# A change to a kernel

A Trainium2 kernel in Tile. Each change is traced through the code before it is run; then its result is given, and at the end why.

## The inputs

From the reference program:

~~~python
kernel_name = 'mk_adaln_attn_ffn_d2_seqx_r4_74af43'
~~~

The reference program's inputs, by name, type and shape:

~~~text
x: float32 [4, 512, 512]
fside_BxSxS_0: float32 [4, 512, 512]
cond_512: float32 [4, 128]
L0_cond_w: float32 [512]
L0_cond_u: float32 [512]
L0_attn_in_proj_w: float32 [2320, 512]
L0_attn_conv_w: float32 [1280, 4]
L0_attn_conv_b: float32 [1280]
L0_attn_dt_bias: float32 [16]
L0_attn_A_log: float32 [16]
L0_attn_D_skip: float32 [16]
L0_attn_norm_w: float32 [1024]
L0_attn_out_proj_w: float32 [512, 1024]
L0_cond2_w: float32 [512]
L0_cond2_u: float32 [512]
L0_ffn_gate_w: float32 [8, 512]
L0_ffn_gate_b: float32 [8]
L0_ffn_w1: float32 [8, 1024, 512]
L0_ffn_b1: float32 [8, 1024]
L0_ffn_w2: float32 [8, 512, 512]
L0_ffn_b2: float32 [8, 512]
L1_cond_w: float32 [512]
L1_cond_u: float32 [512]
L1_attn_w_q: float32 [512, 2048]
L1_attn_w_kv: float32 [512, 1024]
L1_attn_w_dense: float32 [2048, 512]
L1_cond2_w: float32 [512]
L1_cond2_u: float32 [512]
L1_ffn_gate_w: float32 [1408, 512]
L1_ffn_up_w: float32 [1408, 512]
L1_ffn_down_w: float32 [512, 1408]
L1_ffn_gate_s: float32 [1408]
L1_ffn_up_s: float32 [1408]
L1_ffn_down_s: float32 [512]
~~~

## The kernel

This version passes the check below. Parts that the changes do not touch are left out, as marked.

~~~python
from contextlib import ExitStack
import numpy as np
import concourse.bass as bass
import concourse.tile as tile
from concourse import mybir
from concourse.masks import make_identity
from concourse._compat import with_exitstack
F32 = mybir.dt.float32
F32R = mybir.dt.float32r
I32 = mybir.dt.int32
U32 = mybir.dt.uint32
AF = mybir.ActivationFunctionType
ALU = mybir.AluOpType
AX = mybir.AxisListType
PSUM = bass.MemoryType.PSUM
DRAM = bass.MemoryType.DRAM
P = 128
B, T, C = 4, 512, 512
NC = C // P
NT = T // P
DI, DS, NH, HD, KC = 1024, 128, 16, 64, 4
CONV = DI + 2 * DS
NCV = CONV // P
NDI = DI // P
ZW = 256
NZ = DI // ZW
E, I = 8, 512
NI = I // P
CAP = B * T
BLK = 256
NBLK = 2 * B * T // BLK + E - 1
LIKELY = 20
DUMP = E * CAP
ROWS_MOE = DUMP + BLK
W1W = NC * 2 * P
WEW = W1W + C
ALPHA = 1.702
HEADS, GROUPS, KVC = 16, 4, 128
HPG = HEADS // GROUPS
SCALE = KVC ** -0.5
MASKED = -1.0e30
INTER = 1408
NFF = INTER // P
RECIP_SCALE = -float(np.log(2.0)) / 2**23
RECIP_BIAS = float(np.log(2.0)) * (127.0 - 0.0430)
_COLS = [
# ... lines 47 to 59 left out
_COL = {}
# ... lines 61 to 64 left out
NCOLS = _n
_ROWS = [("dt_bias", NH), ("A_log", NH)]
_ROW = {}
# ... lines 68 to 71 left out
NROWS = _n
@with_exitstack
def block_kernel(ctx: ExitStack, tc: tile.TileContext, a: dict, out: bass.AP):
    nc = tc.nc
    const = ctx.enter_context(tc.tile_pool(name="const", bufs=1))
    dram = ctx.enter_context(tc.tile_pool(name="dram", bufs=1, space=DRAM))
    def banks(stack, name, **tags):
        assert sum(tags.values()) <= 8
        pool = stack.enter_context(
            tc.tile_pool(name=name, bufs=1, space=PSUM, reuse_waits="tile")
        )
        return lambda tag, name: pool.tile([P, 512], F32, tag=tag, name=name, bufs=tags[tag])
    def put_hi(eng, hi, src):
        if eng == "a":
            nc.scalar.copy(hi, src)
        elif eng == "v":
            nc.vector.tensor_copy(hi, src)
        else:
            nc.gpsimd.tensor_scalar(hi, src, 1.0, 1.0, ALU.mult, ALU.mult)
    def put_lo(eng, lo, src, hi):
        e = nc.vector if eng == "v" else nc.gpsimd
        e.tensor_tensor(lo, src, hi.bitcast(F32), ALU.subtract)
    def mm3(o, lhs, rhs, start, stop):
        nc.tensor.matmul(o, lhsT=lhs[1], rhs=rhs[0], start=start, stop=False)
        nc.tensor.matmul(o, lhsT=lhs[0], rhs=rhs[1], start=False, stop=False)
        nc.tensor.matmul(o, lhsT=lhs[0], rhs=rhs[0], start=False, stop=stop)
    cols = const.tile([P, NCOLS], F32, name="cols")
    nc.sync.dma_start(out=cols, in_=a["cols"])
    rows = const.tile([P, NROWS], F32, name="rows")
    nc.scalar.dma_start(out=rows, in_=a["rows"].partition_broadcast(P))
    def col(name, i=0, n=1):
        lo = _COL[name][0] + i
        return cols[:, lo : lo + n]
    def row(name):
        lo, hi = _ROW[name]
        return rows[:, lo:hi]
    ident = const.tile([P, P], F32, name="ident")
    make_identity(nc, ident)
    ones = const.tile([P, P], F32, name="ones")
    nc.gpsimd.memset(ones, 1.0)
    def triangle(name, op, step):
        t = const.tile([P, P], F32, name=name)
        nc.gpsimd.affine_select(out=t, in_=ones, compare_op=op, fill=0.0, base=0,
                                pattern=[[step, P]], channel_multiplier=-step)
        return t
# ... lines 117 to 119 left out
    th = const.tile([P, B], F32, name="tf")
# ... lines 121 to 124 left out
    tf_dec = const.tile([P, B], F32, name="tf_dec")
    nc.vector.tensor_scalar(tf_dec, th, 0.25, 0.75, ALU.mult, ALU.add)
    v = const.tile([P, B], F32, name="c_sq")
    nc.vector.tensor_scalar(v, th, 0.05, 0.45, ALU.mult, ALU.add)
    c_log = const.tile([P, B], F32, name="c_log")
    nc.vector.tensor_scalar(c_log, v, 1.115, RECIP_BIAS - 0.9026, ALU.mult, ALU.add)
    c_inv = const.tile([P, B], F32, name="c_inv")
    c_two = const.tile([P, B], F32, name="c_two")
    c = const.tile([P, B], F32, name="c_one")
    nc.vector.tensor_scalar(c, v, 0.746, 0.3355, ALU.mult, ALU.add)
    for _ in range(3):
# ... lines 136 to 141 left out
    ew = const.tile([P, 4 * NC], F32, name="ew")
    nc.scalar.activation(ew, col("wkv_w", 0, 4 * NC), AF.Exp)
    nc.scalar.activation(ew, ew, AF.Exp, scale=-1.0)
    decay = const.tile([P, 4 * NC, B], F32, name="decay")
# ... lines 146 to 151 left out
    d_half = const.tile([P, NDI], F32, name="d_half")
    nc.vector.tensor_scalar(d_half, col("d_skip", 0, NDI), 0.5, None, ALU.mult)
    n_half = const.tile([P, NDI], F32, name="n_half")
    nc.vector.tensor_scalar(n_half, col("norm_w", 0, NDI), 0.5, None, ALU.mult)
    gs_half = const.tile([P, 2, NFF], F32, name="gs_half")
    nc.vector.tensor_scalar(gs_half[:, 0, :], col("gate_s", 0, NFF), 0.5, None, ALU.mult)
    nc.vector.tensor_tensor(gs_half[:, 1, :], gs_half[:, 0, :], col("up_s", 0, NFF), ALU.mult)
    negA = const.tile([P, NH], F32, name="negA")
    nc.scalar.activation(negA, row("A_log"), AF.Exp)
    nc.vector.tensor_scalar(negA, negA, -1.0, None, ALU.mult)
    def scratch(name, shape):
        return dram.tile(shape, F32, name=name)
# ... lines 164 to 170 left out
    tokd = dram.tile([ROWS_MOE, 1], U32, name="tokd")
    ysd = scratch("ysd", [NBLK * BLK, C])
    late = {}
    keep = ctx.enter_context(tc.tile_pool(name="moe_keep", bufs=1, reuse_waits="tile"))
    early = ctx.enter_context(ExitStack())
    wk = early.enter_context(tc.tile_pool(name="wkv", bufs=1, reuse_waits="tile"))
    class Row:
        pass
    def gate_unit(ls, b, cc, tiles, add=nc.gpsimd):
        n = len(ls)
        kt = tiles("kt")
        nc.sync.dma_start(out=kt, in_=a["fT"][cc * P : (cc + 1) * P, b, :])
        def weights(name, u):
            e = tiles(name)
            if u is None:
                nc.vector.tensor_scalar(e[:, 1, :], kt, 30.0, None, ALU.min)
            else:
                nc.vector.tensor_scalar(e[:, 1, :], kt, u, 30.0, ALU.add, ALU.min)
            nc.scalar.activation(e[:, 0, :], e[:, 1, :], AF.Exp)
            nc.gpsimd.tensor_tensor(e[:, 1, :], e[:, 0, :], kt, ALU.mult)
            return e
        ek = weights("ek", None)
        f = tiles("wf")
        r = tiles("wr")
        for i, l in enumerate(ls):
            lc = l * NC + cc
            d1 = decay[:, lc, b : b + 1]
            db = d1.to_broadcast([P, T])
            eu = weights("eu", col("wkv_u", lc))
            for j in range(2):
                e = ek[:, j, :]
                nc.vector.tensor_tensor_scan(f[:, j, i, :], db, e, 0.0, ALU.mult, ALU.add)
                yield
                nc.vector.tensor_tensor_scan(r[:, j, ::-1], db, e[:, ::-1], 0.0, ALU.mult, ALU.add)
                nc.vector.scalar_tensor_tensor(
                    f[:, j, i, : T - 1], r[:, j, 1:], d1, f[:, j, i, : T - 1], ALU.mult, ALU.add
                )
                add.tensor_tensor(f[:, j, i, :], f[:, j, i, :], eu[:, j, :], ALU.add)
                yield
        den, num, q = f[:, 0, :n, :], f[:, 1, :n, :], r[:, :n, :]
        nc.vector.tensor_scalar(den, den, 1e-8, None, ALU.max)
        nc.scalar.activation(
            q, den.bitcast(I32), AF.Exp, scale=RECIP_SCALE, bias=c_log[:, b : b + 1]
        )
        nc.gpsimd.tensor_tensor(den, den, q, ALU.mult)
        yield
        nc.gpsimd.tensor_tensor(num, num, q, ALU.mult)
        nc.scalar.activation(q, den, AF.Square, scale=c_inv[:, b : b + 1], bias=1.0)
        nc.scalar.activation(q, q, AF.Square, bias=0.5)
        yield
        nc.vector.scalar_tensor_tensor(
            num, den, c_two[:, b : b + 1], num, ALU.subtract, ALU.mult
        )
        for i, l in enumerate(ls):
            g = tiles("g")
            nc.vector.scalar_tensor_tensor(g, r[:, i, :], 0.75, f[:, 1, i, :], ALU.add, ALU.mult)
            nc.sync.dma_start(out=gd[l, b][:, cc, :], in_=g)
            ready.add((l, b, cc))
    def wkv_tiles(name):
        if name in ("kt", "g"):
            return wk.tile([P, T], F32, tag=name, name=name, bufs=2)
        shape = [P, 2, 2, T] if name == "wf" else [P, 2, T]
        return wk.tile(shape, F32, tag=name, name=name)
    todo = [((1,), 0, cc) for cc in range(NC)]
    todo += [((0, 1), b, cc) for b in range(1, B) for cc in range(NC)]
    todo += [((2, 3), b, cc) for b in range(B) for cc in range(NC)]
    LATE = 2 * NC
    LAG = -200
    unit = None
    ready = set()
    def step(n, left=0, tiles=wkv_tiles):
        nonlocal unit
        while n and (unit or len(todo) > left):
            if unit is None:
                unit = gate_unit(*todo.pop(0), tiles)
            with tc.high_priority(offset=LAG):
                over = next(unit, unit) is unit
            if over:
                unit = None
            else:
                n -= 1
    def need(l, b, ccs):
        while not all((l, b, cc) in ready for cc in ccs):
            step(1)
    def load_gate(pool, l, b, cc, bufs=2):
        need(l, b, (cc,))
        g = pool.tile([P, T], F32, tag="gl", name="gl", bufs=bufs)
        nc.sync.dma_start(out=g, in_=gd[l, b][:, cc, :])
        return g
    def gated(th, x, g):
        nc.scalar.activation(th, x, AF.Tanh, scale=-0.5)
        nc.vector.scalar_tensor_tensor(th, th, 1.0, g, ALU.subtract, ALU.mult)
        return th
    def two_silu(o, x):
        nc.scalar.activation(o, x, AF.Tanh, scale=0.5)
        nc.vector.scalar_tensor_tensor(o, o, 1.0, x, ALU.add, ALU.mult)
    picks = keep.tile([P, B, NT, 2, E], F32, name="picks")
    w12 = keep.tile([P, B, NT, 2], F32, name="w12")
    rows_of = keep.tile([P, B, NT, 2], F32, name="rows_of")
    slots = keep.tile([P, B, NT, 2], U32, name="slots")
    first_row = keep.tile([P, E], F32, name="first_row")
# ... lines 272 to 274 left out
    with ExitStack() as ph:
        wp = ph.enter_context(tc.tile_pool(name="ssm_w", bufs=1, reuse_waits="tile"))
        sm = ph.enter_context(tc.tile_pool(name="ssm", bufs=1, reuse_waits="tile"))
        bank = banks(ph, "ps_ssm", inp=2, seg=2, tp=2, acc=2)
        b1s = wp.tile([P, E, 3, NI], F32, name="b1s")
# ... lines 280 to 284 left out
        zero = wp.tile([P, ROWS_MOE // P], U32, name="zero")
        nc.gpsimd.memset(zero, 0)
        nothing = wp.tile([P, C], F32, name="nothing")
        nc.gpsimd.memset(nothing, 0.0)
        for i in range(LIKELY * BLK // P, NBLK * BLK // P):
            nc.sync.dma_start(out=ysd[i * P : (i + 1) * P, :], in_=nothing)
        nc.sync.dma_start(out=tokd.rearrange("(p n) o -> p (n o)", p=P), in_=zero)
        tid = wp.tile([P, B * NT], U32, name="tid")
        nc.gpsimd.iota(tid, pattern=[[P, B * NT]], base=0, channel_multiplier=1)
        gw = wp.tile([P, NC, E], F32, name="gw")
        nc.sync.dma_start(out=gw, in_=a["gate_wT"])
        skip = wp.tile([P, NDI, P], F32, name="skip")
        for j in range(NDI):
            nc.gpsimd.tensor_scalar(skip[:, j, :], ident, d_half[:, j : j + 1], 1.0, ALU.mult, ALU.mult)
        before = wp.tile([P, E, E], F32, name="before")
# ... lines 300 to 302 left out
        def raw_split(hl, src, n, eng_hi, eng_lo):
            if n <= T:
                raw = sm.tile([P, T], F32, tag="st", name="raw", bufs=3)[:, :n]
            else:
                raw = sm.tile([P, NDI, P], F32, tag="yT", name="raw")
                raw = raw.rearrange("p k c -> p (k c)")
            nc.sync.dma_start(out=raw, in_=src)
            put_hi(eng_hi, hl[:, 0, :], raw)
            put_lo(eng_lo, hl[:, 1, :], raw, hl[:, 0, :])
        wdt = wp.tile([P, 2, NC * NH], F32R, name="wdt")
        raw_split(wdt, a["wdt"], NC * NH, "a", "v")
        early_w = {}
        def conv_weights(b, m):
            if (b, m) in early_w:
                return early_w.pop((b, m))
            w = wp.tile([P, 2, NC * P], F32R, tag="wx", name="wx", bufs=3)
            if b == 0:
                raw_split(w, a["wx"][m], NC * P, "a", "g")
                nc.sync.dma_start(out=wxd[m].rearrange("p a k c -> p a (k c)"), in_=w.bitcast(F32))
            else:
                nc.sync.dma_start(out=w.bitcast(F32), in_=wxd[m].rearrange("p a k c -> p a (k c)"))
            return w.rearrange("p a (k c) -> p a k c", c=P)
        for m in (NDI, NDI + 1):
            early_w[0, m] = conv_weights(0, m)
        def first_tiles(odd):
            def tile_of(pool, tag, n, bufs=1):
                t = pool.tile([P, n, T], F32, tag=tag, name=tag, bufs=bufs)
                return t
            t = tile_of(sm, "zs", 4, 2) if odd else tile_of(wk, "wf", 4)
            def tiles(name):
                if name == "wf":
                    return t[:, 2:].unsqueeze(2)
                if name == "wr":
                    return t[:, :2]
                if name in ("kt", "g"):
                    return wkv_tiles(name)
                if odd:
                    return tile_of(wk, "wr", 2) if name == "ek" else tile_of(sm, "y", 2, 2)
                return tile_of(wk, name, 2)
# ... lines 342 to 345 left out
        def z_weights(b, j, t2):
            w = wp.tile([P, 2, NC * ZW], F32R, tag="wz", name="wz", bufs=2)
            if b == 0 and t2 == 0:
                raw_split(w, a["wz"][j], NC * ZW, "a", "v")
                nc.sync.dma_start(out=wzd[j].rearrange("p a k c -> p a (k c)"), in_=w.bitcast(F32))
            else:
                nc.sync.dma_start(out=w.bitcast(F32), in_=wzd[j].rearrange("p a k c -> p a (k c)"))
            return w.rearrange("p a (k c) -> p a k c", c=ZW)
        def out_weights(fresh, k2):
            w = wp.tile([P, 2, C], F32, tag="wo", name="wo", bufs=3)
            if fresh:
                nc.sync.dma_start(out=w, in_=a["wo"][:, k2 * 2 : k2 * 2 + 2, :])
                for k in range(2):
                    nc.scalar.activation(
                        w[:, k, :], w[:, k, :], AF.Copy, scale=n_half[:, k2 * 2 + k : k2 * 2 + k + 1]
                    )
                nc.sync.dma_start(out=wod[k2], in_=w)
            else:
                nc.sync.dma_start(out=w, in_=wod[k2])
            return w
        def time_steps(h):
# ... lines 367 to 371 left out
            dtT = sm.tile([NH, T], F32, tag="rowsT", name="dtT")
# ... lines 373 to 379 left out
            def small(name):
                return sm.tile([P, n], F32, tag=name, name=name)
# ... lines 382 to 403 left out
            dt = sm.tile([P, NT, NH], F32, tag="dt", name="dt", bufs=2)
# ... lines 405 to 407 left out
            dA = sm.tile([P, NT, NH], F32, tag="dA", name="dA", bufs=2)
# ... lines 409 to 413 left out
        def conv_chunk(h, b, m):
            w = conv_weights(b, m)
            pc = bank("inp", "pc")
            for k in range(NC):
                mm3(pc, (w[:, 0, k, :], w[:, 1, k, :]), (h[:, 0, k, :], h[:, 1, k, :]),
                    k == 0, k == NC - 1)
            acc = sm.tile([P, T], F32, tag="cv", name="cv", bufs=1)
            nc.scalar.activation(
                acc, pc, AF.Identity, bias=col("conv_b", m), scale=col("conv_w", m * KC + KC - 1)
            )
            for s in range(1, KC):
                nc.vector.scalar_tensor_tensor(
                    acc[:, s:],
                    pc[:, : T - s],
                    col("conv_w", m * KC + KC - 1 - s),
# ... lines 429 to 433 left out
            res = sm.tile([P, T], F32, tag=tag, name=f"xc{m}", bufs=bufs)
            two_silu(res, acc)
            return res
        def z_gates(h, b, t2, zs):
            for j in range(NZ):
                w = z_weights(b, j, t2)
                pz = bank("inp", "pz").rearrange("p (t c) -> p t c", c=ZW)
                for i in range(2):
                    tok = slice((t2 * 2 + i) * P, (t2 * 2 + i + 1) * P)
                    for k in range(NC):
                        mm3(pz[:, i, :], (h[:, 0, k, tok], h[:, 1, k, tok]),
                            (w[:, 0, k, :], w[:, 1, k, :]), k == 0, k == NC - 1)
                two_silu(zs[:, :, j * ZW : (j + 1) * ZW], pz)
                yield
        def heads(ap16, hh):
            return ap16[:, hh * 8 : (hh + 1) * 8].unsqueeze(2).to_broadcast([P, 8, HD])
        def split(ap512):
            return ap512.rearrange("p (h d) -> p h d", d=HD)
        def route(b, t, xs):
# ... lines 453 to 455 left out
            gl = sm.tile([P, NC, P], F32, tag="gt1", name="gt1")
            nc.sync.dma_start(out=gl, in_=gd[1, b][:, :, tok])
            h1 = sm.tile([P, NC, P], F32, tag="h1", name="h1")
# ... lines 459 to 464 left out
            lgT = sm.tile([E, P], F32, tag="lgT", name="lgT")
# ... lines 466 to 469 left out
            hr = sm.tile([P, C], F32, tag="gt1", name="hr")
# ... lines 471 to 473 left out
            def small(name, shape, dt=F32):
                return sm.tile([P, *shape], dt, tag=name, name=name)
# ... lines 476 to 499 left out
            after = keep.tile([P, E], F32, tag="base", name="base", bufs=2)
# ... lines 501 to 508 left out
            slot = sm.tile([P, 2], U32, tag="slot", name="slot", bufs=2)
# ... lines 510 to 525 left out
        def project(b, v):
            h = sm.tile([P, 2, NC, T], F32R, tag="h", name="h")
            for cc in range(NC):
                xg = sm.tile([P, T], F32, tag="xg", name="xg", bufs=2)
# ... lines 530 to 541 left out
            v.zs = [sm.tile([P, 2, DI], F32, tag="zs", name="zs", bufs=2)]
# ... lines 543 to 549 left out
            v.zs.append(sm.tile([P, 2, DI], F32, tag="zs", name="zs", bufs=2))
            yield from z_gates(h, b, 1, v.zs[1])
        def tile_in(v, t):
# ... lines 553 to 558 left out
            v.ex = sm.tile([P, 3, NH], F32, tag="ex", name="ex", bufs=2)
# ... lines 560 to 563 left out
            v.cb = sm.tile([P, P], F32, tag="cb", name="cb", bufs=2)
            nc.vector.tensor_tensor(v.cb, pcb[:, :P], tri_le, ALU.mult)
            v.bt = sm.tile([P, P], F32, tag="bt", name="bt", bufs=2)
            nc.scalar.copy(v.bt, pcb[:, P : 2 * P])
            v.y = sm.tile([P, DI], F32, tag="y", name="y", bufs=2)
            v.ss = sm.tile([P, 2], F32, tag="ss", name="ss", bufs=2)
            v.xdt, v.xdd = [], []
            for hh in range(2):
# ... lines 572 to 576 left out
                xdt = sm.tile([P, 512], F32, tag="xdt", name="xdt", bufs=3)
                nc.vector.tensor_tensor(split(xdt), split(pxt), heads(v.dt[:, t, :], hh), ALU.mult)
                v.xdt.append(xdt)
                if t < NT - 1:
                    xdd = sm.tile([P, 512], F32, tag="xdd", name="xdd", bufs=2)
# ... lines 582 to 585 left out
        def tile_half(v, t, hh):
# ... lines 587 to 596 left out
            for q in range(2):
                h0 = hh * 8 + q * 4
                r = sm.tile([P, 4, P], F32, tag="r", name="r", bufs=2)
# ... lines 600 to 607 left out
                lm = sm.tile([P, 4, P], F32, tag="lm", name="lm", bufs=3)
# ... lines 609 to 618 left out
            if not first:
                pyo = bank("acc", "pyo")
                nc.tensor.matmul(pyo, lhsT=v.Cc[:, tok], rhs=v.st[hh], start=True, stop=True)
                yo = sm.tile([P, 512], F32, tag="tmp", name="yo", bufs=2)
# ... lines 623 to 627 left out
            if not last:
                pst = bank("acc", "pst")
                nc.tensor.matmul(pst, lhsT=v.bt, rhs=v.xdd[hh], start=True, stop=True)
                st = sm.tile([P, 512], F32, tag="st", name="st", bufs=3)
# ... lines 632 to 639 left out
            sq = sm.tile([P, 512], F32, tag="tmp", name="sq", bufs=2)
            nc.scalar.activation(sq, y, AF.Square, accum_out=v.ss[:, hh : hh + 1])
        def tile_out(b, t, y, ss):
            tok = slice(t * P, (t + 1) * P)
            v = sm.tile([P, 3], F32, tag="rs", name="rs", bufs=2)
# ... lines 645 to 655 left out
            yT = sm.tile([P, NDI, P], F32, tag="yT", name="yT")
# ... lines 657 to 676 left out
            xs = sm.tile([P, NC, P], F32, tag="xs", name="xs")
# ... lines 678 to 681 left out
        PLAN = ((1, 0, 1, 2), (1, 1, 1, 3), (2, 1, 2, 2), (0, 2, 3, 1))
        START = (0,) * 13 + (1,) * 10
        RATE = ((4, 4, 4, 4), (1, 1, 1, 1), (1, 2, 2, 3), (0, 0, 0, 0))
        def advance(parts, n):
            for _ in range(n):
                next(parts, None)
        v = Row()
        parts = project(0, v)
        for i in range(23):
            advance(parts, 1)
            step(START[i])
        done = None
        for b in range(B):
            v.st = [None, None]
            for t in range(NT):
                def on(i):
                    step(RATE[b][i], 16)
                    if b + 1 < B or t == 0:
                        advance(parts, PLAN[t][i])
                if t == 1:
                    ahead = Row()
                    parts = project(b + 1, ahead)
                tile_in(v, t)
                on(0)
# ... lines 706 to 715 left out
    tab = keep.tile([P, 3, NBLK], I32, name="tab")
    with ExitStack() as ph:
        sm = ph.enter_context(tc.tile_pool(name="tab", bufs=1, reuse_waits="tile"))
        def small(name, shape):
            return sm.tile([P, *shape], F32, name=name)
# ... lines 721 to 725 left out
        full = small("full", [E, CAP // BLK])
# ... lines 727 to 775 left out
    with ExitStack() as ph:
        wp = ph.enter_context(tc.tile_pool(name="moe_w", bufs=1, reuse_waits="tile"))
        sm = ph.enter_context(tc.tile_pool(name="moe", bufs=2, reuse_waits="tile"))
        bank = banks(ph, "ps_moe", tp=2, gl=2, acc=4)
        def block_in(i):
            v = Row()
            v.i = i
            v.e = nc.sync.value_load(tab[0:1, 0, i : i + 1], min_val=0, max_val=E - 1)
            r0 = nc.sync.value_load(tab[0:1, 1, i : i + 1], min_val=0, max_val=DUMP)
            tok = sm.tile([P, 2], U32, tag="tok", name="tok")
            nc.sync.dma_start(
                out=tok, in_=tokd[bass.ds(r0, BLK), :].rearrange("(n p) o -> p (n o)", p=P)
            )
            hr = sm.tile([P, 2, C], F32, tag="hr", name="hr")
            for n in range(2):
                nc.gpsimd.indirect_dma_start(
                    out=hr[:, n, :], out_offset=None, in_=hsd,
                    in_offset=bass.IndirectOffsetOnAxis(ap=tok[:, n : n + 1], axis=0),
                )
            v.b1 = sm.tile([P, 3, NI], F32, tag="b1", name="b1")
            nc.sync.dma_start(
                out=v.b1.rearrange("p g j -> p (g j)"),
                in_=b1d[bass.ds(v.e, 1)].rearrange("o p f -> p (o f)"),
            )
            v.b2 = sm.tile([P, C], F32, tag="b2", name="b2", bufs=3)
            nc.sync.dma_start(out=v.b2, in_=a["b2"][bass.ds(v.e, 1), :].to_broadcast([P, C]))
            v.hT = sm.tile([P, 2, NC, BLK], F32R, tag="hT", name="hT")
            for k2 in range(NC // 2):
                pt = bank("tp", "pht")
                for k in range(2):
                    for n in range(2):
                        c0 = (k2 * 2 + k) * P
                        nc.tensor.transpose(
                            pt[:, (k * 2 + n) * P : (k * 2 + n + 1) * P], hr[:, n, c0 : c0 + P], ident
                        )
                ptv = pt.rearrange("p (k t) -> p k t", t=BLK)
                ks = slice(k2 * 2, k2 * 2 + 2)
                put_hi("a", v.hT[:, 0, ks, :], ptv)
                put_lo("v", v.hT[:, 1, ks, :], ptv, v.hT[:, 0, ks, :])
            return v
        def load_weights(v, j):
            raw = wp.tile([P, WEW], F32, tag="wraw", name="wraw", bufs=4)
            nc.sync.dma_start(
                out=raw, in_=a["we"][bass.ds(v.e, 1), j].rearrange("o p f -> p (o f)")
            )
            w = wp.tile([P, 2, WEW], F32R, tag="whl", name="whl", bufs=8)
            put_hi("a", w[:, 0, :], raw)
            put_lo("g" if j == NI - 1 else "v", w[:, 1, :], raw, w[:, 0, :])
            return w
        def first_product(v, j, w):
# ... lines 826 to 831 left out
            th = sm.tile([P, BLK], F32, tag="th", name="th")
# ... lines 833 to 835 left out
            sg = sm.tile([P, BLK], F32, tag="sg", name="sg")
# ... lines 837 to 841 left out
            y = sm.tile([P, 2, BLK], F32R, tag="y", name="y", bufs=4)
# ... lines 843 to 845 left out
        def second_product(v, j, y, w2):
            if j == 0:
                v.po = [bank("acc", "po") for _ in range(2)]
            for n in range(2):
                ts = slice(n * P, (n + 1) * P)
                mm3(v.po[n], (y[:, 0, ts], y[:, 1, ts]), (w2[:, 0, :], w2[:, 1, :]),
                    j == 0, j == NI - 1)
            if j == NI - 1:
                ot = sm.tile([P, 2, C], F32, tag="ot", name="ot")
                for n in range(2):
                    nc.vector.scalar_tensor_tensor(
                        ot[:, n, :], v.po[n], 0.5, v.b2, ALU.mult, ALU.add
                    )
                rows = ysd[v.i * BLK : (v.i + 1) * BLK, :]
                nc.gpsimd.dma_start(out=rows.rearrange("(n p) c -> p n c", p=P), in_=ot)
        def blocks(first, last):
            v = block_in(first)
            ws = [load_weights(v, j) for j in range(3)]
            behind = []
            for i in range(first, last + 1):
                for j in range(NI):
                    if j == 0 and i < last:
                        ahead = block_in(i + 1)
                    if j == 0:
                        ws.append(load_weights(v, NI - 1))
                    elif i < last:
                        ws.append(load_weights(ahead, j - 1))
                    now = first_product(v, j, ws.pop(0))
                    behind.append(now)
                    if len(behind) > 2:
                        second_product(*behind.pop(0))
                    step(1, LATE)
                v = ahead if i < last else None
            for late_one in behind:
                second_product(*late_one)
        blocks(0, LIKELY - 1)
        used = nc.values_load(tab[0:1, 2, LIKELY : LIKELY + 1], min_val=0, max_val=E)
        with tc.If(used < E):
            blocks(LIKELY, NBLK - 1)
    early.close()
    with ExitStack() as ph:
        wa = ph.enter_context(tc.tile_pool(name="att_w", bufs=2, reuse_waits="tile"))
        sm = ph.enter_context(tc.tile_pool(name="att", bufs=2, reuse_waits="tile"))
        mask = wa.tile([P, P], F32, name="mask", bufs=1)
        nc.gpsimd.memset(mask, 0.0)
        nc.gpsimd.affine_select(out=mask, in_=mask, compare_op=ALU.is_ge, fill=MASKED, base=0,
                                pattern=[[-1, P]], channel_multiplier=1)
        def weights(name, i):
            tag, bufs = ("wd", HPG + 1) if name == "wd" else ("w4", 6)
            w = wa.tile([P, 2, 512], F32R, tag=tag, name=name, bufs=bufs)
            if (name, i) in late:
                nc.sync.dma_start(out=w.bitcast(F32), in_=late[name, i])
            else:
                late[name, i] = scratch(f"{name}d_{i}", [P, 2, 512])
                raw = wa.tile([P, 512], F32, tag="raw", name="raw", bufs=2)
                nc.sync.dma_start(out=raw, in_=a[name][i])
                put_hi("a", w[:, 0, :], raw)
                put_lo("v" if name in ("fg", "fu") else "g", w[:, 1, :], raw, w[:, 0, :])
                nc.sync.dma_start(out=late[name, i], in_=w.bitcast(F32))
            return w
        def combine(b, bank):
            x = sm.tile([P, NC, T], F32, tag="x", name="x")
            nc.sync.dma_start(out=x, in_=x1d[b])
            for t in range(NT):
                ys = []
                for i in range(2):
                    y = sm.tile([P, C], F32, tag=f"yg{i}", name=f"yg{i}")
# ... lines 913 to 930 left out
        def gate(l, b, x):
            h = sm.tile([P, 2, NC, T], F32R, tag="h", name="h")
            for cc in range(NC):
                th = sm.tile([P, T], F32, tag="th", name="th")
                hf = gated(th, x[:, cc, :], load_gate(sm, l, b, cc))
                put_hi("a", h[:, 0, cc, :], hf)
                put_lo("v", h[:, 1, cc, :], hf, h[:, 0, cc, :])
            return h
        def keys_values(h, bank):
            kT = sm.tile([P, GROUPS, 2, T], F32R, tag="kT", name="kT", bufs=1)
            for g in range(GROUPS):
                w = weights("wk", g).rearrange("p a (k c) -> p a k c", c=KVC)
                pk = bank("q", "pk")
                for k in range(NC):
                    mm3(pk, (w[:, 0, k, :], w[:, 1, k, :]), (h[:, 0, k, :], h[:, 1, k, :]),
                        k == 0, k == NC - 1)
                put_hi("a", kT[:, g, 0, :], pk)
                put_lo("v", kT[:, g, 1, :], pk, kT[:, g, 0, :])
            v = sm.tile([P, NT, 2, GROUPS * KVC], F32R, tag="v", name="v", bufs=1)
            w = [weights("wv", k) for k in range(NC)]
            for t in range(NT):
                tok = slice(t * P, (t + 1) * P)
                pv = bank("q", "pv")
                for k in range(NC):
                    mm3(pv, (h[:, 0, k, tok], h[:, 1, k, tok]), (w[k][:, 0, :], w[k][:, 1, :]),
                        k == 0, k == NC - 1)
                put_hi("a", v[:, t, 0, :], pv)
                put_lo("v", v[:, t, 1, :], pv, v[:, t, 0, :])
            return kT, v
        def attend(x, h, kT, v, bank, between):
            def queries(i):
                o = Row()
                o.g = i // HPG
                wq = weights("wq", i).rearrange("p a (k c) -> p a k c", c=KVC)
                o.wd = weights("wd", i)
                pq = bank("q", "pq")
                for k in range(NC):
                    mm3(pq, (wq[:, 0, k, :], wq[:, 1, k, :]), (h[:, 0, k, :], h[:, 1, k, :]),
                        k == 0, k == NC - 1)
                o.q = sm.tile([P, 2, T], F32R, tag="q", name="q")
                nc.scalar.mul(o.q[:, 0, :], pq, SCALE)
                nc.vector.scalar_tensor_tensor(
                    o.q[:, 1, :], pq, SCALE, o.q[:, 0, :].bitcast(F32), ALU.mult, ALU.subtract
                )
                return o
            def probabilities(o, qi):
# ... lines 977 to 982 left out
                nmax = sm.tile([P, 1], F32, tag="nmax", name="nmax", bufs=4)
                nc.vector.tensor_reduce(nmax, psc[:, :n], AX.X, ALU.max, negate=True)
                pr = sm.tile([P, T], F32, tag="pr", name="pr", bufs=PR)
                rsum = sm.tile([P, 1], F32, tag="rsum", name="rsum", bufs=4)
# ... lines 987 to 1003 left out
            def context(o):
                pctx = bank("acc", "pctx")
                gs = slice(o.g * KVC, (o.g + 1) * KVC)
                for kj in range(NT):
                    at = (0, 4, 7, 9, 10)[kj : kj + 2]
                    mm3(pctx[:, kj * P :], (v[:, kj, 0, gs], v[:, kj, 1, gs]),
                        (o.pT[:, 0, at[0] : at[1], :], o.pT[:, 1, at[0] : at[1], :]),
                        kj == 0, kj == NT - 1)
                o.cx = sm.tile([P, 2, T], F32R, tag="cx", name="cx", bufs=HPG + 1)
                put_hi("a", o.cx[:, 0, :], pctx)
                put_lo("v", o.cx[:, 1, :], pctx, o.cx[:, 0, :])
            def dense(os, m):
                ms = slice(m * P, (m + 1) * P)
                po = bank("acc", "pd")
                for i, o in enumerate(os):
                    mm3(po, (o.wd[:, 0, ms], o.wd[:, 1, ms]), (o.cx[:, 0, :], o.cx[:, 1, :]),
                        i == 0, i == HPG - 1)
                nc.vector.tensor_tensor(x[:, m, :], x[:, m, :], po, ALU.add)
            os = [queries(0)]
            for i in range(HEADS + 1):
                prs = []
                if i < HEADS:
                    o = os[i]
                    o.pT = sm.tile([P, 2, NT * (NT + 1) // 2, P], F32R, tag="pT", name="pT")
# ... lines 1028 to 1031 left out
                if i:
                    context(os[i - 1])
                for qi, pr in enumerate(prs):
                    transposed(o, qi, pr)
                if i and i % HPG == 0:
                    for m in range(NC):
                        dense(os[i - HPG : i], m)
                if i == 2 * HPG:
                    between()
        PR = 4
        spare = []
        def att_tiles(name):
            if name in ("kt", "g"):
                return sm.tile([P, T], F32, tag="pr", name=name, bufs=PR)
            if name == "eu":
                return sm.tile([P, 2, T], F32, tag="q", name=name)
            if name == "wr":
                return spare.pop()
            t = sm.tile([P, 2, NT * (NT + 1) // 2, P], F32, tag="pT", name=name)
            t = t.rearrange("p a n q -> p (a n q)")[:, : 4 * T]
            t = t.rearrange("p (a b t) -> p a b t", a=2, b=2)
            if name == "wf":
                return t
            spare.append(t[:, 1])
            return t[:, 0]
        def feed_forward(b, x, h, bank):
            po = [bank("out", "pfo") for _ in range(NC)]
            def inner(i):
                pgu = [bank("gu", "pfg"), bank("gu", "pfu")]
                for g, name in enumerate(("fg", "fu")):
                    w = weights(name, i).rearrange("p a (k c) -> p a k c", c=P)
                    for k in range(NC):
                        mm3(pgu[g], (w[:, 0, k, :], w[:, 1, k, :]),
                            (h[:, 0, k, :], h[:, 1, k, :]), k == 0, k == NC - 1)
                w = weights("fd", i)
                hf = sm.tile([P, T], F32, tag="th", name="hf")
                nc.scalar.activation(hf, pgu[0], AF.Tanh, scale=gs_half[:, 0, i : i + 1])
                nc.vector.scalar_tensor_tensor(hf, hf, 1.0, pgu[0], ALU.add, ALU.mult)
                nc.vector.scalar_tensor_tensor(
                    hf, pgu[1], gs_half[:, 1, i : i + 1], hf, ALU.mult, ALU.mult
                )
                hd = sm.tile([P, 2, T], F32R, tag="cx", name="hd", bufs=HPG + 1)
                put_hi("a", hd[:, 0, :], hf)
                put_lo("v", hd[:, 1, :], hf, hd[:, 0, :])
                return i, w, hd
            def outer(i, w, hd):
                for m in range(NC):
                    c0 = m * P
                    mm3(po[m], (w[:, 0, c0 : c0 + P], w[:, 1, c0 : c0 + P]),
                        (hd[:, 0, :], hd[:, 1, :]), i == 0, i == NFF - 1)
            behind = None
            for i in range(NFF):
                now = inner(i)
                if behind:
                    outer(*behind)
                behind = now
                if b < 2:
                    step(4, (1 - b) * NC, att_tiles)
            outer(*behind)
            for m in range(NC):
                ot = sm.tile([P, T], F32, tag="th", name="ot")
                nc.vector.scalar_tensor_tensor(
                    ot, po[m], col("down_s", m), x[:, m, :], ALU.mult, ALU.add
                )
                nc.sync.dma_start(out=out[m * P : (m + 1) * P, b, :], in_=ot)
        nxt = {}
        def prepare_row(b, bank):
            if b < B:
                x = combine(b, bank)
                nxt[b] = x, gate(2, b, x)
        for b in range(B):
            with ExitStack() as pa:
                bank = banks(pa, f"ps_att{b}", q=2, sc=2, tp=2, acc=2)
                if b == 0:
                    prepare_row(0, bank)
                    kv = keys_values(nxt[0][1], bank)
                x, h = nxt.pop(b)
                attend(x, h, *kv, bank, lambda: prepare_row(b + 1, bank))
                h = gate(3, b, x)
                if b + 1 < B:
                    kv = keys_values(nxt[b + 1][1], bank)
            with ExitStack() as pf:
                feed_forward(b, x, h, banks(pf, f"ps_ff{b}", gu=4, out=4))
def _lay_out(n):
    def chunks(v):
        return np.asarray(v).reshape(-1, P).T
    def by_in(w, m):
        w = np.asarray(w)
        k = w.shape[1] // P
        return w.reshape(-1, m, k, P).transpose(0, 3, 2, 1).reshape(-1, P, k * m)
    wkv = ("L0_cond", "L0_cond2", "L1_cond", "L1_cond2")
    w1, b1 = np.asarray(n["L0_ffn_w1"]), np.asarray(n["L0_ffn_b1"])
    w2 = np.asarray(n["L0_ffn_w2"])
    inp = np.asarray(n["L0_attn_in_proj_w"])
    def pad(v):
        v = np.asarray(v).reshape(-1, 1)
        return np.concatenate([v, np.zeros((P - len(v), 1), v.dtype)])
    w1c = w1.reshape(E, NI, P, 2, NC, P).transpose(0, 1, 5, 4, 3, 2).reshape(E, NI, P, W1W)
    w2c = w2.reshape(E, C, NI, P).transpose(0, 2, 3, 1)
    cols = {
        "wkv_w": np.concatenate([chunks(n[f"{c}_w"]) for c in wkv], 1),
        "wkv_u": np.concatenate([chunks(n[f"{c}_u"]) for c in wkv], 1),
        "condT": np.asarray(n["cond_512"]).T,
        "conv_w": np.asarray(n["L0_attn_conv_w"]).reshape(NCV, P, KC).transpose(1, 0, 2).reshape(P, -1),
        "conv_b": chunks(n["L0_attn_conv_b"]),
        "norm_w": chunks(n["L0_attn_norm_w"]),
        "d_skip": chunks(np.repeat(np.asarray(n["L0_attn_D_skip"]), HD)),
        "b1": b1.reshape(E, NI, P, 2).transpose(2, 0, 3, 1).reshape(P, -1),
        "gate_b": pad(n["L0_ffn_gate_b"]),
        "gate_s": chunks(n["L1_ffn_gate_s"]),
        "up_s": chunks(n["L1_ffn_up_s"]),
        "down_s": chunks(n["L1_ffn_down_s"]),
    }
    rows = {
        "dt_bias": n["L0_attn_dt_bias"],
        "A_log": n["L0_attn_A_log"],
    }
    wq = np.asarray(n["L1_attn_w_q"]).reshape(NC, P, HEADS, KVC).transpose(2, 1, 0, 3)
    wkv_ = np.asarray(n["L1_attn_w_kv"]).reshape(NC, P, 2, GROUPS, KVC)
    wd = np.asarray(n["L1_attn_w_dense"]).reshape(HEADS, P, C)
    got = {
        "cols": np.concatenate([cols[k] for k, _ in _COLS], 1),
        "rows": np.concatenate([np.asarray(rows[k]) for k, _ in _ROWS]),
        "xT": np.asarray(n["x"]).transpose(2, 0, 1),
        "fT": np.asarray(n["fside_BxSxS_0"]).transpose(2, 0, 1),
        "wx": by_in(inp[DI : DI + CONV], P),
        "wz": by_in(inp[:DI], ZW),
        "wdt": by_in(inp[DI + CONV :], NH)[0],
        "wo": np.asarray(n["L0_attn_out_proj_w"]).T.reshape(NDI, P, C).transpose(1, 0, 2),
        "gate_wT": np.asarray(n["L0_ffn_gate_w"]).T.reshape(NC, P, E).transpose(1, 0, 2),
        "we": np.concatenate([w1c, w2c], 3),
        "b2": n["L0_ffn_b2"],
        "wk": wkv_[:, :, 0].transpose(2, 1, 0, 3).reshape(GROUPS, P, -1),
        "wv": wkv_[:, :, 1].reshape(NC, P, -1),
        "wq": wq.reshape(HEADS, P, -1),
        "wd": wd,
        "fg": by_in(n["L1_ffn_gate_w"], P),
        "fu": by_in(n["L1_ffn_up_w"], P),
        "fd": np.asarray(n["L1_ffn_down_w"]).T.reshape(NFF, P, C),
    }
    return {k: np.ascontiguousarray(v) for k, v in got.items()}
def kernel(**inputs):
# ... lines 1174 to 1177 left out
    for name, v in _lay_out(inputs).items():
        arrays[f"in_{name}"] = v
        aps[name] = nc.dram_tensor(
            f"in_{name}", v.shape, mybir.dt.from_np(v.dtype), kind="ExternalInput"
        ).ap()
    out = nc.dram_tensor("out_0", (C, B, T), F32, kind="ExternalOutput").ap()
# ... lines 1184 to 1188 left out
~~~

## The check

Each version is built for the chip and then run in the instruction-level simulator with its race detector on. The run must end, and the outputs must be finite and agree with the reference within bounds. A version can fail by a data race, a semaphore race, a deadlock, NaN or inf, wrong values, a read of memory that it has not written, or a refusal by the build. The simulator fills memory that was never written with NaN and refuses most reads of bytes that still belong to an earlier tile. Tile gives a tile its slot at its first write; tiles of one tag take their slots in the order in which the code first writes them, while other ready work may be reordered; a deadlock over slots is found when the kernel is built.

## Change 1, to the kernel above

~~~diff
--- before.py
+++ after.py
@@ -1,4 +1,4 @@
-from contextlib import ExitStack
+from contextlib import ExitStack, contextmanager
 import numpy as np
 import concourse.bass as bass
 import concourse.tile as tile
@@ -83,14 +83,19 @@
         return lambda tag, name: pool.tile([P, 512], F32, tag=tag, name=name, bufs=tags[tag])
     def put_hi(eng, hi, src):
         if eng == "a":
-            nc.scalar.copy(hi, src)
-        elif eng == "v":
-            nc.vector.tensor_copy(hi, src)
-        else:
-            nc.gpsimd.tensor_scalar(hi, src, 1.0, 1.0, ALU.mult, ALU.mult)
+            return nc.scalar.copy(hi, src)
+        if eng == "v":
+            return nc.vector.tensor_copy(hi, src)
+        return nc.gpsimd.tensor_scalar(hi, src, 1.0, 1.0, ALU.mult, ALU.mult)
     def put_lo(eng, lo, src, hi):
         e = nc.vector if eng == "v" else nc.gpsimd
-        e.tensor_tensor(lo, src, hi.bitcast(F32), ALU.subtract)
+        return e.tensor_tensor(lo, src, hi.bitcast(F32), ALU.subtract)
+    @contextmanager
+    def behind_all(instructions):
+        with ExitStack() as es:
+            for i in instructions:
+                es.enter_context(tc.issue_after(i.ins))
+            yield
     def mm3(o, lhs, rhs, start, stop):
         nc.tensor.matmul(o, lhsT=lhs[1], rhs=rhs[0], start=start, stop=False)
         nc.tensor.matmul(o, lhsT=lhs[0], rhs=rhs[1], start=False, stop=False)
@@ -234,7 +239,8 @@
     todo = [((1,), 0, cc) for cc in range(NC)]
     todo += [((0, 1), b, cc) for b in range(1, B) for cc in range(NC)]
     todo += [((2, 3), b, cc) for b in range(B) for cc in range(NC)]
-    LATE = 2 * NC
+    LEFT = 4 * NC
+    LATE = NC
     LAG = -200
     unit = None
     ready = set()
@@ -284,7 +290,7 @@
         nc.sync.dma_start(out=b1d.rearrange("e p f -> p e f"), in_=b1s.rearrange("p e g j -> p e (g j)"))
         zero = wp.tile([P, ROWS_MOE // P], U32, name="zero")
         nc.gpsimd.memset(zero, 0)
-        nothing = wp.tile([P, C], F32, name="nothing")
+        nothing = sm.tile([P, T], F32, tag="xdt", name="nothing", bufs=3)
         nc.gpsimd.memset(nothing, 0.0)
         for i in range(LIKELY * BLK // P, NBLK * BLK // P):
             nc.sync.dma_start(out=ysd[i * P : (i + 1) * P, :], in_=nothing)
@@ -417,7 +423,7 @@
             for k in range(NC):
                 mm3(pc, (w[:, 0, k, :], w[:, 1, k, :]), (h[:, 0, k, :], h[:, 1, k, :]),
                     k == 0, k == NC - 1)
-            acc = sm.tile([P, T], F32, tag="cv", name="cv", bufs=1)
+            acc = sm.tile([P, T], F32, tag="cv", name="cv", bufs=2)
             nc.scalar.activation(
                 acc, pc, AF.Identity, bias=col("conv_b", m), scale=col("conv_w", m * KC + KC - 1)
             )
@@ -695,7 +701,7 @@
             v.st = [None, None]
             for t in range(NT):
                 def on(i):
-                    step(RATE[b][i], 16)
+                    step(RATE[b][i], LEFT)
                     if b + 1 < B or t == 0:
                         advance(parts, PLAN[t][i])
                 if t == 1:
@@ -788,7 +794,7 @@
             )
             hr = sm.tile([P, 2, C], F32, tag="hr", name="hr")
             for n in range(2):
-                nc.gpsimd.indirect_dma_start(
+                gathered = nc.gpsimd.indirect_dma_start(
                     out=hr[:, n, :], out_offset=None, in_=hsd,
                     in_offset=bass.IndirectOffsetOnAxis(ap=tok[:, n : n + 1], axis=0),
                 )
@@ -810,8 +816,9 @@
                         )
                 ptv = pt.rearrange("p (k t) -> p k t", t=BLK)
                 ks = slice(k2 * 2, k2 * 2 + 2)
-                put_hi("a", v.hT[:, 0, ks, :], ptv)
-                put_lo("v", v.hT[:, 1, ks, :], ptv, v.hT[:, 0, ks, :])
+                hi = put_hi("a", v.hT[:, 0, ks, :], ptv)
+                lo = put_lo("v", v.hT[:, 1, ks, :], ptv, v.hT[:, 0, ks, :])
+            v.begun = gathered, hi, lo
             return v
         def load_weights(v, j):
             raw = wp.tile([P, WEW], F32, tag="wraw", name="wraw", bufs=4)
@@ -858,7 +865,7 @@
                     )
                 rows = ysd[v.i * BLK : (v.i + 1) * BLK, :]
                 nc.gpsimd.dma_start(out=rows.rearrange("(n p) c -> p n c", p=P), in_=ot)
-        def blocks(first, last):
+        def blocks(first, last, gates):
             v = block_in(first)
             ws = [load_weights(v, j) for j in range(3)]
             behind = []
@@ -874,14 +881,21 @@
                     behind.append(now)
                     if len(behind) > 2:
                         second_product(*behind.pop(0))
+                    if gates:
+                        if i == 0 and j == 0:
+                            begun = v.begun
+                        with behind_all(begun):
+                            step(1 + j % 2, LATE)
+                v = ahead if i < last else None
+            if gates:
+                while unit or len(todo) > LATE:
                     step(1, LATE)
-                v = ahead if i < last else None
             for late_one in behind:
                 second_product(*late_one)
-        blocks(0, LIKELY - 1)
+        blocks(0, LIKELY - 1, True)
         used = nc.values_load(tab[0:1, 2, LIKELY : LIKELY + 1], min_val=0, max_val=E)
         with tc.If(used < E):
-            blocks(LIKELY, NBLK - 1)
+            blocks(LIKELY, NBLK - 1, False)
     early.close()
     with ExitStack() as ph:
         wa = ph.enter_context(tc.tile_pool(name="att_w", bufs=2, reuse_waits="tile"))
@@ -890,7 +904,10 @@
         nc.gpsimd.memset(mask, 0.0)
         nc.gpsimd.affine_select(out=mask, in_=mask, compare_op=ALU.is_ge, fill=MASKED, base=0,
                                 pattern=[[-1, P]], channel_multiplier=1)
+        fetched = {}
         def weights(name, i):
+            if (name, i) in fetched:
+                return fetched.pop((name, i))
             tag, bufs = ("wd", HPG + 1) if name == "wd" else ("w4", 6)
             w = wa.tile([P, 2, 512], F32R, tag=tag, name=name, bufs=bufs)
             if (name, i) in late:
@@ -957,7 +974,9 @@
                 put_hi("a", v[:, t, 0, :], pv)
                 put_lo("v", v[:, t, 1, :], pv, v[:, t, 0, :])
             return kT, v
-        def attend(x, h, kT, v, bank, between):
+        full = None
+        def attend(b, x, h, kT, v, bank, between):
+            nonlocal full
             def queries(i):
                 o = Row()
                 o.g = i // HPG
@@ -1038,7 +1057,12 @@
                         dense(os[i - HPG : i], m)
                 if i == 2 * HPG:
                     between()
+                inspect(3)
+                if b == 0 and i == 12:
+                    full = any_lo(bank)
         PR = 4
+        HOST = (2, 2, 0, 0)
+        FFLAG = 100
         spare = []
         def att_tiles(name):
             if name in ("kt", "g"):
@@ -1054,16 +1078,56 @@
                 return t
             spare.append(t[:, 1])
             return t[:, 0]
-        def feed_forward(b, x, h, bank):
+        bits = wa.tile([P, 256], U32, name="bits", bufs=1)
+        nc.gpsimd.memset(bits, 0)
+        unseen = [(name, i) for i in range(NFF) for name in ("fg", "fu", "fd")]
+        def inspect(n):
+            for _ in range(n):
+                if unseen:
+                    name, i = unseen.pop()
+                    raw = sm.tile([P, T], F32, tag="yg1", name="seen")
+                    nc.sync.dma_start(out=raw, in_=a[name][i])
+                    for k in range(2):
+                        nc.vector.tensor_tensor(
+                            bits, bits, raw[:, k * 256 : (k + 1) * 256].bitcast(U32), ALU.bitwise_or
+                        )
+        def any_lo(bank):
+            nc.vector.tensor_scalar(bits, bits, 0xFFFF, None, ALU.bitwise_and)
+            low = sm.tile([P, 256], F32, tag="th", name="low")
+            nc.vector.tensor_copy(low, bits)
+            most = sm.tile([P, 1], F32, tag="nmax", name="most", bufs=4)
+            nc.vector.tensor_reduce(most, low, AX.X, ALU.max)
+            total = bank("q", "total")
+            nc.tensor.matmul(total[:, :1], lhsT=ones, rhs=most, start=True, stop=True)
+            flag = wa.tile([P, 1], I32, name="flag", bufs=1)
+            nc.vector.tensor_scalar(flag, total[:, :1], 1.0, None, ALU.min)
+            return nc.values_load(flag[0:1, 0:1], min_val=0, max_val=1)
+        def feed_forward(b, x, h, bank, plain, units):
             po = [bank("out", "pfo") for _ in range(NC)]
+            def weights_of(name, i):
+                w = wa.tile([P, 2, 512], F32R, tag="w4", name=name, bufs=6)
+                if plain:
+                    nc.sync.dma_start(out=w[:, 0, :].bitcast(F32), in_=a[name][i])
+                else:
+                    raw = wa.tile([P, 512], F32, tag="raw", name="raw", bufs=2)
+                    nc.sync.dma_start(out=raw, in_=a[name][i])
+                    put_hi("a", w[:, 0, :], raw)
+                    put_lo("g", w[:, 1, :], raw, w[:, 0, :])
+                return w
+            def mm(o, w, cs, r, start, stop):
+                if plain:
+                    nc.tensor.matmul(o, lhsT=w[:, 0, cs], rhs=r[1], start=start, stop=False)
+                    nc.tensor.matmul(o, lhsT=w[:, 0, cs], rhs=r[0], start=False, stop=stop)
+                else:
+                    mm3(o, (w[:, 0, cs], w[:, 1, cs]), r, start, stop)
             def inner(i):
                 pgu = [bank("gu", "pfg"), bank("gu", "pfu")]
                 for g, name in enumerate(("fg", "fu")):
-                    w = weights(name, i).rearrange("p a (k c) -> p a k c", c=P)
+                    w = weights_of(name, i)
                     for k in range(NC):
-                        mm3(pgu[g], (w[:, 0, k, :], w[:, 1, k, :]),
-                            (h[:, 0, k, :], h[:, 1, k, :]), k == 0, k == NC - 1)
-                w = weights("fd", i)
+                        mm(pgu[g], w, slice(k * P, (k + 1) * P), (h[:, 0, k, :], h[:, 1, k, :]),
+                           k == 0, k == NC - 1)
+                w = weights_of("fd", i)
                 hf = sm.tile([P, T], F32, tag="th", name="hf")
                 nc.scalar.activation(hf, pgu[0], AF.Tanh, scale=gs_half[:, 0, i : i + 1])
                 nc.vector.scalar_tensor_tensor(hf, hf, 1.0, pgu[0], ALU.add, ALU.mult)
@@ -1076,17 +1140,21 @@
                 return i, w, hd
             def outer(i, w, hd):
                 for m in range(NC):
-                    c0 = m * P
-                    mm3(po[m], (w[:, 0, c0 : c0 + P], w[:, 1, c0 : c0 + P]),
-                        (hd[:, 0, :], hd[:, 1, :]), i == 0, i == NFF - 1)
+                    mm(po[m], w, slice(m * P, (m + 1) * P), (hd[:, 0, :], hd[:, 1, :]),
+                       i == 0, i == NFF - 1)
+            def pieces():
+                for u in units:
+                    yield from gate_unit(*u, att_tiles)
+            gates = pieces()
             behind = None
             for i in range(NFF):
                 now = inner(i)
                 if behind:
                     outer(*behind)
                 behind = now
-                if b < 2:
-                    step(4, (1 - b) * NC, att_tiles)
+                with tc.high_priority(offset=-FFLAG):
+                    for _ in range(-(-11 * len(units) // NFF)):
+                        next(gates, None)
             outer(*behind)
             for m in range(NC):
                 ot = sm.tile([P, T], F32, tag="th", name="ot")
@@ -1106,12 +1174,21 @@
                     prepare_row(0, bank)
                     kv = keys_values(nxt[0][1], bank)
                 x, h = nxt.pop(b)
-                attend(x, h, *kv, bank, lambda: prepare_row(b + 1, bank))
+                attend(b, x, h, *kv, bank, lambda: prepare_row(b + 1, bank))
                 h = gate(3, b, x)
                 if b + 1 < B:
                     kv = keys_values(nxt[b + 1][1], bank)
             with ExitStack() as pf:
-                feed_forward(b, x, h, banks(pf, f"ps_ff{b}", gu=4, out=4))
+                bank = banks(pf, f"ps_ff{b}", gu=4, out=4)
+                if b + 1 < B:
+                    for i in range(2):
+                        for name in ("wq", "wd"):
+                            fetched[name, i] = weights(name, i)
+                units = [todo.pop(0) for _ in range(min(HOST[b], len(todo)))]
+                with tc.If(full == 0) as plain:
+                    feed_forward(b, x, h, bank, True, units)
+                with plain.Else():
+                    feed_forward(b, x, h, bank, False, units)
 def _lay_out(n):
     def chunks(v):
         return np.asarray(v).reshape(-1, P).T
~~~

### Trace

1. Hunks, in diff order.
 - `put_hi`/`put_lo` return their instruction; `behind_all` nests `tc.issue_after(i.ins)`.
 - `LEFT = 4 * NC` replaces the literal 16; `LATE` goes from 8 to 4.
 - `nothing` moves from `wp` to `sm` tag "xdt"; `cv` goes from 1 buffer to 2.
 - `block_in` keeps `gathered`, `hi`, `lo` in `v.begun`; `blocks` gets `gates`, paced steps and a drain loop.
 - `weights` consults `fetched`; two "wq" and two "wd" tiles are loaded before each feed-forward.
 - `attend` calls `inspect(3)`, and at b=0, i=12 `any_lo`, which produces `full`.
 - `feed_forward` is traced twice, under `tc.If(full == 0)` and its `Else`, with `plain` and `units`.

2. SSM space and `nothing`. `nothing` was [P,512] F32, 2048 bytes, in `wp`. The second `cv` buffer is also 2048 bytes. "xdt" already had `bufs=3` with [P,512], so the phase total is unchanged. `nothing` is memset, read by DMAs for i = 40..45 (NBLK is 23), then done. `sm` is opened above that line. Later xdt tiles need a slot that only those six DMAs hold. Closed.

3. Unit counting. `todo` is 4+12+16 = 32 units. The SSM steps in `on` stop at 16 left, as before. In MoE, `while unit or len(todo) > LATE: step(1, LATE)` ends with `unit` None and four units: ((2,3),3,cc) for cc = 0..3. Could `need` later call `step` with `wkv_tiles` after `early.close()`? Attention reads (2,0),(3,0),(2,1),(3,1),(2,2),(3,2) from the ready set. (2,3) is first read by `prepare_row(3)` inside attend of b=2. HOST is (2,2,0,0), so the last four are traced in feed-forwards 0 and 1, before that. `need` finds them ready.

4. Do the two hosted units finish within a feed-forward? A unit with two l values yields 2·2·2 = 8 times, plus 2: ten. Two units yield 20 times, and a 21st `next` runs the last tail. The loop makes ceil(22/11) = 2 calls for each of 11 trips, 22 in all. The `ready.add` for both therefore runs, with the gd writes in both branches. For b = 2 and 3 the range is 0. `spare` gets one push by "ek" and one pop by "wr" per unit, so it balances over both traces.

5. `behind_all`. `begun` is set at i=0, j=0 and stays block 0's. Can an edge make a cycle? The block-0 gather needs `hsd`, `tokd` and the tables, which come from the SSM and table phases; the gate units those need were traced earlier, and what is left serves gates `l` = 2 and 3. `lo` needs the PE transposes of `hr`; none of these needs a gate instruction stepped here. The `wk` tags belong to gate units by now. A gate unit that straddles the phase only waits longer. The gathers, `hi` and `lo` come earlier in the trace on Pool, ScalarE and VectorE, so edges point backward. `begun` is defined before its first use.

6. `blocks(..., False)` calls no step, so no gate work is in the conditional MoE block. The drain precedes it.

7. "w4" slots. Two "wq" tiles stay live across the feed-forward, leaving 4 of 6. In `inner(i)` live tiles are fg, fu, fd and the previous fd: four at most; fg of i+1 needs only outer(i-1) or the products of i, all traced before. If slots rotated strictly, the fifth feed-forward tile would wait for the held "wq". The passing code bears on this: tag "h" has two buffers, and its first-write order is h2(b), h2(b+1), h3(b), h2(b+2). That last tile is written at i=8 of attend b+1, when h2(b+1) is still read by `queries` up to 15. Only h3(b)'s slot is free then, so slots likely come from a free pool. "wd" holds 2 of 5, while four plus one are needed in attend, in the same order. No cycle.

8. `fetched` content. At b=0 "wq" 0 and 1 and "wd" 0 and 1 are already in `late`, so these are reloads of scratch that was written. Next row's `queries` pops them. fg, fu, fd no longer use `late`, so no DRAM scratch is written only in one branch.

9. `inspect`. `unseen` has 33 names; i = 0..10 consume 3 each, done before i=12. `raw` [P,512] matches `a[name][i]`: `by_in` gives [11,P,512], `fd` [11,P,512]. "yg1" has two slots, each freed after two VectorE ORs. `bits` is memset first. SBUF uint32 bitwise ops are legal on VectorE, and the Trainium skill's page on DVE scalar operands states that bit ops in raw-bit mode are exact.

10. `any_lo`. After the AND, values are at most 65535; the copy to F32 is exact; the sum over 128 partitions is at most 8388480, below 2^24. `total` goes to PSUM bank tag "q" with start=True, read only in column 0, which was written. min with 1.0 into I32 gives 0 or 1, within the load's bounds. `most` uses "nmax" [P,1]; `low` fits in "th". `nonlocal full` binds block_kernel's name; the earlier table tile called `full` is no longer used, and `full = None` precedes. It is set before the first `tc.If`.

11. `plain` numerics. Flag 0 means every FFN weight has zero low 16 bits, at most 8 significant bits. A hi/lo split then has lo zero, so mm3's first term vanishes and the two remaining products are kept: w·r[1] and w·r[0]. `w[:, 1, :]` is unwritten and unread. DMA into a bitcast F32R tile is the form `weights` already uses. If the flag is 1, the Else does the full split, with GpSimd reading SBUF only.

12. PSUM. gu=4 plus out=4 is 8 banks. Each branch takes four "out" banks, all evacuated by its `ot` ops before the next. Each `po[m]` is one group per bank: start at i=0, stop at i=10. In `mm` the first matmul carries start, the second stop. No group shares a bank.

13. Attention space, close to the limit. `wa`: mask 512, wd 20480, w4 24576, raw 4096, bits 1024, flag 32 = 50720. `sm`: x 16384, yg 8192, h 32768, th 4096, gl 4096, kT 16384, v 16384, q 8192, nmax and rsum 256, pr 8192, pT 20480, cx 20480 = 155904. `keep`: 1024+128·3+32+64+288 = 1792. `const`: cols 193 words 800, rows 128, ident and ones 1024, seven [P,B] tiles 224, ew 64, decay 256, halves 32+32+96, negA 64 = 2720, plus two or three triangles in omitted lines, 1024 to 1536. Total 212160 to 212672.

14. The limit, about 208 KiB by the Trainium skill's SBUF page, is about 212,800. The sum fits by about 150 to 650 bytes; omitted lines in `probabilities` and `combine` could add small tiles, which cannot be settled here.

15. If/Else ordering. `x`, `h` and `fetched` tiles are written before and read in or after the blocks; Tile orders them. The gd tiles written in either branch are read by attend b=2 or later. `full == 0` as a condition rests on the same kind of value as `used < E`.

16. Weighing. No data, semaphore or slot fault is met. What remains is a refusal over space or over the `full == 0` condition, neither shown. The riskiest new access is the held "wq" pair during the feed-forward, closed by free-pool slots and a peak of four other live tiles. The forecast is a pass.

Verdict before the run: it passes the check (chance of passing: 77 in 100).

### Result

The version deadlocked.

~~~text
DeadlockException: Deadlock detected!
Tile x_18531 (needed by I-18532, InstDMACopy from kernel.py::925) is waiting for a slot of tag 'x' (without tag= or offset=, a tile's tag is its name) of pool 'att' (bufs=2); all of that tag's slots are held by x_13260, x_14844.
Tile yg0_18565 (needed by I-18568, InstDMACopy from kernel.py::930) is waiting for a slot of tag 'yg0' (without tag= or offset=, a tile's tag is its name) of pool 'att' (bufs=2); all of that tag's slots are held by yg0_18533, yg0_18549.
Tile yg1_22105 (needed by I-22108, InstDMACopy from kernel.py::930) is waiting for a slot of tag 'yg1' (without tag= or offset=, a tile's tag is its name) of pool 'att' (bufs=2); all of that tag's slots are held by yg1_18569, yg1_18585.
Tile wd_17891 (needed by I-17892, InstDMACopy from kernel.py::914) is waiting for a slot of tag 'wd' (without tag= or offset=, a tile's tag is its name) of pool 'att_w' (bufs=5); all of that tag's slots are held by wd_16116, wd_16120, wd_17558, wd_17669, wd_17780.
Tile gl_18613 (needed by I-18614, InstDMACopy from kernel.py::264) is waiting for a slot of tag 'gl' (without tag= or offset=, a tile's tag is its name) of pool 'att' (bufs=2); all of that tag's slots are held by gl_18599, gl_18606.
Tile fg_16129 (needed by I-16122, BassTileConditionalBlock from kernel.py::1188) is waiting for a slot of tag 'w4' of pool 'att_w' (bufs=6); only 2 of that tag's slots are held (by wq_16114, wq_16118), but this control-flow block can't start until as many are free as its body uses.
If the tiles on a line above must be live at the same time, raise bufs= for their tag or give some of them another tag.
  line 1261, in kernel: with tile.TileContext(nc) as tc:
~~~

## Trying a fix

The line for `fg_16129` names the root: the conditional block I-16122 needs as many free "w4" slots as its body uses, and two of six are held by `wq_16114` and `wq_16118`. Those are the tiles of `fetched[name, i] = weights(name, i)`, loaded just before `tc.If(full == 0)` and popped only by the next row's `queries`, behind the block. Each branch writes 33 "w4" tiles, so its body uses all six slots and four free ones do not start it. The x, yg, gl and wd lines are later-row work queued behind that block. The change's early fetch sets it off. A repair must keep held tiles out of a tag that the body uses. Splitting six slots into two for "wq" and four for "w4" keeps the fetch and the space total.

~~~diff
--- before.py
+++ after.py
@@ -909,5 +909,5 @@
             if (name, i) in fetched:
                 return fetched.pop((name, i))
-            tag, bufs = ("wd", HPG + 1) if name == "wd" else ("w4", 6)
+            tag, bufs = {"wd": ("wd", HPG + 1), "wq": ("wq", 2)}.get(name, ("w4", 4))
             w = wa.tile([P, 2, 512], F32R, tag=tag, name=name, bufs=bufs)
             if (name, i) in late:
@@ -1106,5 +1106,5 @@
             po = [bank("out", "pfo") for _ in range(NC)]
             def weights_of(name, i):
-                w = wa.tile([P, 2, 512], F32R, tag="w4", name=name, bufs=6)
+                w = wa.tile([P, 2, 512], F32R, tag="w4", name=name, bufs=4)
                 if plain:
                     nc.sync.dma_start(out=w[:, 0, :].bitcast(F32), in_=a[name][i])
~~~

The block now asks for at most four "w4" slots, all released once `keys_values` has finished; the held "wq" pair has its own tag. Four slots cover the four live "wv" tiles and, in `inner`, fg, fu, fd and the previous fd. `queries` consumes each "wq" tile at once, so two suffice. Space stays at six tiles of 4096 bytes. The remaining risk is a fault hidden by the deadlock, in the branches or the hosted units. Chance of passing: 82 in 100.

The patched version was refused by the build.

~~~text
DOES NOT COMPILE: [INTERNAL_ERROR] [NCC_INLA001] Unhandled exception with message: === BIR verification failed ===
Reason: Instruction output is consumed by FP32r matmult I-16131 but is not rounded to FP32r
Instruction: I-16130
Opcode: DMACopy
Instruction Source: (DMACopy: I-16130)Source Kernel "kernel:"File "kernel.py",line 1110
Output index: 0
Argument AP:
Access Pattern: [[1024,128],[1,512]]
Offset: 0
Memory Location: {fg_16129}@SB<0,24096>(128x4096)#Internal DebugInfo: <fg_16129||[128, 2, 512]>
[cut]
~~~

### A second try, on top of the first

The first try's slot deadlock is gone; the build now shows a refusal it hid. `fg_16129` is written by DMACopy I-16130 (line 1110, output pattern [[1024,128],[1,512]], offset 0) and read by FP32r matmult I-16131; the message, cut after its trace begins, says that output is not rounded to FP32r. Offset 0 with 512 elements is `w[:, 0, :]`. The change's line under `if plain:` copies `a[name][i]` there directly, so no engine rounds it; `bitcast(F32)` only renames the bytes. The accepted reloads in `weights` read scratch that was stored from tiles split by `put_hi` and `put_lo`. The same line serves fg, fu and fd. A repair can supply a rounding write: stage in `raw`, then `put_hi` in both branches, with `put_lo` only for the full split.

~~~diff
--- before.py
+++ after.py
@@ -1107,10 +1107,8 @@
             def weights_of(name, i):
                 w = wa.tile([P, 2, 512], F32R, tag="w4", name=name, bufs=4)
-                if plain:
-                    nc.sync.dma_start(out=w[:, 0, :].bitcast(F32), in_=a[name][i])
-                else:
-                    raw = wa.tile([P, 512], F32, tag="raw", name="raw", bufs=2)
-                    nc.sync.dma_start(out=raw, in_=a[name][i])
-                    put_hi("a", w[:, 0, :], raw)
+                raw = wa.tile([P, 512], F32, tag="raw", name="raw", bufs=2)
+                nc.sync.dma_start(out=raw, in_=a[name][i])
+                put_hi("a", w[:, 0, :], raw)
+                if not plain:
                     put_lo("g", w[:, 1, :], raw, w[:, 0, :])
                 return w
~~~

Every half that the FP32r matmuls of the plain branch read is now written by ScalarE or VectorE, as in code that already built. Weights with zero low 16 bits should pass the rounding unchanged, so two products per matmul still suffice. Tag "raw" exists with two slots, both free when the block starts, so the space total stays. The remaining risk is a race or value fault in the conditional blocks, which no run has reached yet. Chance of passing: 80 in 100.

The patched version passed the check.

The run confirms both cures for the check: the block gets its slots, and the build accepts the rounded weights. The patched version was not run on a chip. The build covers both branches, but the run takes only the one that the flag picks. Given up are two slots of depth for every tile still under "w4", the feed-forward's included, four for the "wq" tiles, and the direct load: the plain branch now stages each weight in `raw` and adds a ScalarE copy. Its two-product form stays. That branch runs only where the flag has shown the low 16 bits to be zero, so the added copy should change no value there; it meets the build's rule about what writes an FP32r operand. The first try's sentence that a repair must keep held tiles out of a tag that the body uses is too strict: fetching after the block would also free the slots, and a shared tag works where it has slots beyond those that the body uses.

## Why change 1 failed

Two rules decide the case. A control-flow block starts only when each tag has as many free slots as its body uses for the tiles first written in it; the first message shows this for `w4`. An FP32r matmul may not consume a plain float32 copy of the kernel's own input: as the second message puts it, that output is not rounded to FP32r.

In the passing kernel `feed_forward` stood in no `tc.If`, and the `late_one` loop emptied `behind` before the MoE block. Each "w4" tile came through `weights`, which split the fresh input with `put_hi` and `put_lo` and reloaded only what such a split had stored.

On a chip. The build stops while the instructions are being ordered, so no program exists and nothing reaches a chip.

The trace in hindsight. Step 7 went wrong. It counted live tiles ("four at most") and let the body take "w4" slots one at a time beside the held wq pair. That holds for straight-line code. It assumed, unchecked, that a body under `with tc.If(full == 0) as plain:` is served the same way; an `If` scheduled as a discrete unit should have prompted the question of what it needs at its start.

Step 11 went wrong too. It accepted the direct load because "DMA into a bitcast F32R tile is the form `weights` already uses". The form is the same, but the source is not: `late` holds halves that were already split, `a[name][i]` holds raw input. That fault showed only once the deadlock was gone.

Step 15 looked at data ordering around the block and at its condition, never at slots. Step 16 then named the right place, the held "wq" pair, as the riskiest access and closed it with step 7's count.

Step 10 has a slip: `full` is set before the first `tc.If(full == 0)`, but the MoE phase's `tc.If(used < E)` comes earlier. Step 1 has another: it has the tiles loaded before each feed-forward, but `if b + 1 < B:` leaves out the last row. Neither bears on either result.

To carry over. When a body is moved under `tc.If`, and tiles are loaded before it for use after it, check each tag the body uses: the slots it uses for tiles first written in it must all be free at its start, so tiles held across the block need a tag of their own, or slots in the shared tag beyond those that the body uses. When a load replaces a split, check also that what an FP32r matmul reads still comes from a rounding write, not only that the copy has a familiar form.
